# A change to a kernel

A Trainium2 kernel in Tile. Each change is traced through the code before it is run; then its result is given, and at the end why.

## The inputs

From the reference program:

~~~python
kernel_name = 'mk_prb_d1_jaxref_r4_d62a74'
_drawn_inputs = setup_inputs
def setup_inputs(seed: int=0):
    np.random.seed(seed)
    _w = jnp.asarray
    def _L0_attn_setup():
        import jax, jax.numpy as jnp
        import numpy as np
        B, N, D = (4, 1024, 256)
        H, F = (16, 64)
        HD = D // H
        EPS_ATTN = 1e-08
        EPS_LN = 1e-05
        def _layernorm(x, gamma, beta):
            mu = jnp.mean(x, axis=-1, keepdims=True)
            var = jnp.var(x, axis=-1, keepdims=True)
            return (x - mu) * jax.lax.rsqrt(var + EPS_LN) * gamma + beta
        key = jax.random.key(seed)
        ks = jax.random.split(key, 10)
        def kaiming(k, shape):
            fan_in = shape[1]
            return jax.random.normal(k, shape, jnp.float32) * jnp.sqrt(2.0 / fan_in)
        pm = jax.random.normal(ks[0], (H, HD, F), jnp.float32)
        return {'x': jax.random.normal(ks[1], (B, N, D), jnp.float32), 'proj': pm, 'w_qkv': kaiming(ks[2], (3 * D, D)), 'w_out': kaiming(ks[3], (D, D)), 'b_out': jnp.zeros((D,), jnp.float32), 'gamma': jnp.ones((D,), jnp.float32), 'beta': jnp.zeros((D,), jnp.float32), 'w1': kaiming(ks[4], (4 * D, D)), 'b1': jnp.zeros((4 * D,), jnp.float32), 'w2': kaiming(ks[5], (D, 4 * D)), 'b2': jnp.zeros((D,), jnp.float32)}
    _L0_attn_in = _L0_attn_setup()
    def _L0_ffn_setup():
        import jax, jax.numpy as jnp
        import numpy as np
        LN_EPS = 0.001
        EPS = 1e-05
        QB = 128.0
        def ste_round(x):
            return x + jax.lax.stop_gradient(jnp.round(x) - x)
        key = jax.random.key(seed)
        k1, k2 = jax.random.split(key)
        x = jax.random.normal(k1, (4, 2048, 256), dtype=jnp.float32)
        weight = jax.random.normal(k2, (256, 256), dtype=jnp.float32) * 0.02
        ln_gamma = jnp.ones((256,), dtype=jnp.float32)
        ln_beta = jnp.zeros((256,), dtype=jnp.float32)
        return {'x': x, 'weight': weight, 'ln_gamma': ln_gamma, 'ln_beta': ln_beta}
    _L0_ffn_in = _L0_ffn_setup()
    _d = {'L0_attn_x': _L0_attn_in['x'], 'L0_attn_proj': _L0_attn_in['proj'], 'L0_attn_w_qkv': _L0_attn_in['w_qkv'], 'L0_attn_w_out': _L0_attn_in['w_out'], 'L0_attn_b_out': _L0_attn_in['b_out'], 'L0_attn_gamma': _L0_attn_in['gamma'], 'L0_attn_beta': _L0_attn_in['beta'], 'L0_attn_w1': _L0_attn_in['w1'], 'L0_attn_b1': _L0_attn_in['b1'], 'L0_attn_w2': _L0_attn_in['w2'], 'L0_attn_b2': _L0_attn_in['b2'], 'L0_ffn_weight': _L0_ffn_in['weight'], 'L0_ffn_ln_gamma': _L0_ffn_in['ln_gamma'], 'L0_ffn_ln_beta': _L0_ffn_in['ln_beta']}
    _x0 = _d['L0_attn_x']
    _d['L0_attn_x'] = jax.random.normal(jax.random.fold_in(jax.random.key(seed), 1), (8, 2048, 256), dtype=_x0.dtype)
    del _x0
    return _d
def setup_inputs(seed=0):
    import zlib
    import numpy as np
    out = dict(_drawn_inputs(seed))
    spreads = {'L0_attn_b_out': (0.0, 0.1),
     'L0_attn_gamma': (1.0, 0.2),
     'L0_attn_beta': (0.0, 0.1),
     'L0_attn_b1': (0.0, 0.1),
     'L0_attn_b2': (0.0, 0.1),
     'L0_ffn_ln_gamma': (1.0, 0.6),
     'L0_ffn_ln_beta': (0.0, 0.73)}
    factors = {'L0_attn_proj': 8.607}
    for name, (base, spread) in spreads.items():
        noise = np.random.default_rng([zlib.crc32(name.encode()), seed]).standard_normal(out[name].shape)
        drawn = base * np.exp(spread * noise) if base else spread * noise
        out[name] = jnp.asarray(drawn.astype(out[name].dtype))
    for name, factor in factors.items():
        out[name] = (out[name] * factor).astype(out[name].dtype)
    return out
~~~

## The kernel

This version passes the check below.

~~~python
from contextlib import ExitStack
import concourse.bass as bass
import concourse.tile as tile
from concourse import bass_isa, mybir
from concourse._compat import with_exitstack
from concourse.masks import make_identity
F32 = mybir.dt.float32
FR = mybir.dt.float32r
AF = mybir.ActivationFunctionType
ALU = mybir.AluOpType
AX = mybir.AxisListType
P = 128
TB = 512
NT = TB // P
QB = 128.0
EPS_OUTER = 1e-5
EPS_ATTN_LN = 1e-5
EPS_FFN_LN = 1e-3
EPS_ATTN = 1e-8
EPS_QUANT = 1e-5
@with_exitstack
def tile_linear_attention_and_ternary_ffn(
    ctx: ExitStack,
    tc: tile.TileContext,
    x: bass.AP,
    proj: bass.AP,
    w_qkvT: bass.AP,
    w_outT: bass.AP,
    w1T: bass.AP,
    w2T: bass.AP,
    w_ffn: bass.AP,
    b_out: bass.AP,
    gamma: bass.AP,
    beta: bass.AP,
    b2: bass.AP,
    ln_gamma: bass.AP,
    ln_beta: bass.AP,
    gamma_c: bass.AP,
    beta_c: bass.AP,
    b1_c: bass.AP,
    ln_gamma_c: bass.AP,
    ln_beta_c: bass.AP,
    out: bass.AP,
    n_batch: int,
):
    nc = tc.nc
    T, D = x.shape
    H, HD, F = proj.shape
    NC = D // P
    NPAIR = H * F // P
    PPC = NPAIR // NC
    NF = w1T.shape[1] // P
    NB = T // TB
    BPB = NB // n_batch
    HD2 = 2 * HD
    const = ctx.enter_context(tc.tile_pool(name="const", bufs=1))
    small = ctx.enter_context(tc.tile_pool(name="small", bufs=4))
    dram = ctx.enter_context(tc.tile_pool(name="dram", bufs=3, space=bass.MemoryType.DRAM))
    dram1 = ctx.enter_context(tc.tile_pool(name="dram1", bufs=1, space=bass.MemoryType.DRAM))
    psum = ctx.enter_context(tc.tile_pool(name="psum", bufs=8, space=bass.MemoryType.PSUM))
    def bank(name):
        return psum.tile([P, TB], F32, tag="ps", name=name)
    x_v = x.rearrange("(n p t) d -> n p t d", p=P, t=NT)
    out_v = out.rearrange("(n p t) d -> n p t d", p=P, t=NT)
    def f32(t):
        return t.bitcast(F32)
    ident = const.tile([P, P], F32, name="ident")
    make_identity(nc, ident)
    nhalf = const.tile([P, NT], F32, name="nhalf")
    nc.vector.memset(nhalf, -0.5)
    eps_attn = const.tile([P, 1], F32, name="eps_attn")
    nc.vector.memset(eps_attn, EPS_ATTN)
    wq_s = const.tile([P, 2, NC, D], FR, name="wq_s")
    w1_s = const.tile([P, 2, NC, NF * P], FR, name="w1_s")
    w2_s = const.tile([P, 2, NF, D], FR, name="w2_s")
    wo_s = const.tile([P, NC, D], F32, name="wo_s")
    phi = const.tile([3 * HD2, NPAIR, P], FR, name="phi")
    mv1 = const.tile([P, NB, NT, 2], F32, name="mv1")
    rs1 = const.tile([P, NB, NT], F32, name="rs1")
    mv2 = const.tile([P, NB, NT, 2], F32, name="mv2")
    rs2 = const.tile([P, NB, NT], F32, name="rs2")
    kv_d = dram1.tile([n_batch, P, NPAIR, 2, HD2], F32, name="kv_d")
    g_c = const.tile([P, NC], F32, name="g_c")
    be_c = const.tile([P, NC], F32, name="be_c")
    b1_s = const.tile([P, NF], F32, name="b1_s")
    s_c = const.tile([P, NC], F32, name="s_c")
    o_c = const.tile([P, NC], F32, name="o_c")
    out_scale = const.tile([P, 1], F32, name="out_scale")
    wt = const.tile([P, NC, D], FR, name="wt")
    bo_r = const.tile([P, D], F32, name="bo_r")
    g_r = const.tile([P, D], F32, name="g_r")
    be_r = const.tile([P, D], F32, name="be_r")
    bb2_r = const.tile([P, D], F32, name="bb2_r")
    def row(r):
        return r.unsqueeze(1).to_broadcast([P, NT, D])
    def moments(src, mv, ts):
        st = small.tile([P, NT, 6], F32, tag="st", name="st", bufs=6)
        for t in ts:
            nc.vector.bn_stats(st[:, t, :], src[:, t, :])
        for t in ts:
            nc.vector.bn_aggr(mv[:, t, :], st[:, t, :])
    def scales(mv, rs, eps):
        nc.gpsimd.tensor_scalar(rs, mv[:, :, 1], eps, None, ALU.add)
        nc.gpsimd.tensor_tensor(rs, rs, nhalf, ALU.pow)
        nc.gpsimd.tensor_scalar(mv[:, :, 0], mv[:, :, 0], -1.0, None, ALU.mult)
    def normalize(eng, dst, src, mv, rs, ts):
        for t in ts:
            eng.tensor_scalar(
                dst[:, t, :], src[:, t, :], mv[:, t, 0:1], rs[:, t : t + 1], ALU.add, ALU.mult
            )
    def product(ps, lhs, rhs, start, stop):
        nc.tensor.matmul(ps, lhs[0], rhs[0], start=start, stop=False)
        nc.tensor.matmul(ps, lhs[0], rhs[1], start=False, stop=False)
        nc.tensor.matmul(ps, lhs[1], rhs[0], start=False, stop=stop)
    def transposed(src, c, name):
        ps = bank(name)
        for t in range(NT):
            nc.tensor.transpose(ps[:, t * P : (t + 1) * P], src[:, t, c * P : (c + 1) * P], ident)
        return ps
    def high(hi, ps):
        nc.scalar.copy(hi, ps)
    def low(lo, ps, hi):
        nc.vector.tensor_tensor(lo, ps, f32(hi), ALU.subtract)
    class Plan:
        def __init__(self):
            self.steps = []
        def at(self, time, step, *args):
            self.steps.append((time, len(self.steps), step, args))
        def run(self):
            for _, _, step, args in sorted(self.steps, key=lambda s: s[:2]):
                step(*args)
    def split_transposed(plan, pool, src, tag, name, times):
        xT = [None] * NC
        hold = {}
        def turn(c):
            xT[c] = pool.tile([P, 2, TB], FR, tag=tag, name=f"{name}_{c}")
            hold[c] = transposed(src(), c, f"ps_{name}_{c}")
            high(xT[c][:, 0, :], hold[c])
        for c in range(NC):
            plan.at(times[c][0], turn, c)
            plan.at(times[c][1], lambda c=c: low(xT[c][:, 1, :], hold.pop(c), xT[c][:, 0, :]))
        return xT
    def stacked(plan, pool, w, xT, tag, name, times):
        S = [None] * NC
        hold = {}
        def project(o):
            ps = bank(f"ps_{name}_{o}")
            os = slice(o * P, (o + 1) * P)
            for c in range(NC):
                product(
                    ps, (w[:, 0, c, os], w[:, 1, c, os]), (xT[c][:, 0, :], xT[c][:, 1, :]),
                    c == 0, c == NC - 1,
                )
            s = pool.tile([P, 2, TB], FR, tag=tag + "s", name=f"{name}s_{o}")
            high(s[:, 0, :], ps)
            hold[o] = ps, s
        def stack(o):
            ps, s = hold.pop(o)
            low(s[:, 1, :], ps, s[:, 0, :])
            d = dram.tile([2, P, TB], F32, tag=tag + "d", name=f"{name}d_{o}")
            nc.sync.dma_start(out=d.rearrange("s p n -> p s n"), in_=f32(s))
            S[o] = pool.tile([3 * HD2, PPC, TB], FR, tag=tag + "S", name=f"{name}S_{o}")
            for q, part in enumerate((0, 1, 0)):
                nc.sync.dma_start(
                    out=f32(S[o][q * HD2 : (q + 1) * HD2]),
                    in_=d[part].rearrange("(j p) n -> p j n", p=HD2),
                )
        for o in range(NC):
            plan.at(times[o][0], project, o)
            plan.at(times[o][1], stack, o)
        return S
    def features(plan, pool, make, keep, time, lag):
        hold = []
        def exponential():
            ps = make()
            e = pool.tile([P, TB], F32, tag="e", name="e", bufs=3)
            nc.scalar.activation(e, ps, AF.Relu, scale=-1.0)
            nc.scalar.activation(e, e, AF.Exp, scale=-1.0)
            hold.append((ps, e))
        def join():
            ps, e = hold.pop()
            nc.vector.scalar_tensor_tensor(keep(), ps, 0.0, e, ALU.max, ALU.add)
        plan.at(time, exponential)
        plan.at(time + lag, join)
    def cast(eng, dst, src):
        eng.tensor_scalar(dst, src, 1.0, 0.0, ALU.mult, ALU.add)
    with ExitStack() as first:
        pa = first.enter_context(tc.tile_pool(name="pa", bufs=2))
        pa1 = first.enter_context(tc.tile_pool(name="pa1", bufs=1))
        lg_r = pa1.tile([P, D], F32, name="lg_r")
        lb_r = pa1.tile([P, D], F32, name="lb_r")
        far_b = pa1.tile([P, NB], F32, name="far_b")
        v1 = []
        for i in range(2):
            v = pa1.tile([P, NT, H, 2, HD], F32, name=f"v1_{i}")
            nc.gpsimd.memset(v[:, :, :, 1, :].rearrange("p t h d -> p (t h) d"), 1.0)
            v1.append(v)
        kv_b = []
        for n in range(2):
            t = pa1.tile([P, NPAIR, 2, HD2], F32, name=f"kv_b{n}")
            nc.gpsimd.memset(t, 0.0)
            kv_b.append(t)
        xs = {}
        def load_a(i):
            xs[i] = pa.tile([P, NT, D], F32, tag="x", name=f"xa_{i}", bufs=3)
            nc.sync.dma_start(out=xs[i], in_=x_v[i])
        load_a(0)
        wk_s = pa1.tile([P, 2, NC, D], FR, name="wk_s")
        wv_s = pa1.tile([P, 2, NC, D], FR, name="wv_s")
        wqkv_v = w_qkvT.rearrange("(c p) o -> p c o", p=P)
        def weight(src, name):
            w = pa.tile([P, NC, D], F32, tag="w", name=name)
            nc.sync.dma_start(out=w, in_=src)
            return w
        def split_weight(dst, w):
            nc.vector.tensor_copy(dst[:, 0], w)
            nc.vector.tensor_tensor(dst[:, 1], w, f32(dst[:, 0]), ALU.subtract)
        wk_f = weight(wqkv_v[:, :, D : 2 * D], "wk_f")
        wv_f = weight(wqkv_v[:, :, 2 * D :], "wv_f")
        load_a(1)
        ph = pa1.tile([3 * HD2, NPAIR, P], F32, name="ph")
        nc.gpsimd.memset(ph, 0.0)
        proj_v = proj.rearrange("(r g) d f -> g d r f", g=2)
        for q in range(3):
            for g in range(2):
                nc.scalar.dma_start(
                    out=ph[q * HD2 + g * HD : q * HD2 + (g + 1) * HD, :, g * F : (g + 1) * F],
                    in_=proj_v[g],
                )
        for tile_, src in ((lg_r, ln_gamma), (lb_r, ln_beta)):
            nc.gpsimd.dma_start(out=tile_, in_=src.to_broadcast([P, D]))
        nc.gpsimd.dma_start(out=wo_s, in_=w_outT.rearrange("(c p) o -> p c o", p=P))
        for tile_, src in ((bo_r, b_out), (g_r, gamma), (be_r, beta), (bb2_r, b2)):
            nc.gpsimd.dma_start(out=tile_, in_=src.to_broadcast([P, D]))
        for tile_, src in (
            (g_c, gamma_c), (be_c, beta_c), (b1_s, b1_c), (s_c, ln_gamma_c), (o_c, ln_beta_c)
        ):
            nc.gpsimd.dma_start(out=tile_, in_=src)
        def first_weights():
            split_weight(wk_s, wk_f)
            split_weight(wv_s, wv_f)
            nc.vector.tensor_copy(phi, ph)
            nc.vector.tensor_tensor(
                phi[2 * HD2 :], ph[2 * HD2 :], f32(phi[2 * HD2 :]), ALU.subtract
            )
        w1_v = w1T.rearrange("(c p) o -> p c o", p=P)
        w2_v = w2T.rearrange("(c p) o -> p c o", p=P)
        NQ = NF * P // D
        def first_layer(q):
            cols = slice(q * D, (q + 1) * D)
            w = weight(w1_v[:, :, cols], f"w1_{q}")
            ps = bank(f"psb1_{q}")
            for f in range(D // P):
                for c in range(NC):
                    nc.tensor.matmul(
                        ps[:, f : f + 1], w[:, c, f * P : (f + 1) * P], be_c[:, c : c + 1],
                        start=(c == 0), stop=(c == NC - 1),
                    )
            fs = slice(q * D // P, (q + 1) * D // P)
            nc.vector.tensor_tensor(b1_s[:, fs], ps[:, : D // P], b1_s[:, fs], ALU.add)
            for c in range(NC):
                nc.vector.tensor_scalar(
                    w[:, c, :], w[:, c, :], g_c[:, c : c + 1], None, ALU.mult
                )
            nc.vector.tensor_copy(w1_s[:, 0, :, cols], w)
            nc.vector.tensor_tensor(
                w1_s[:, 1, :, cols], w, f32(w1_s[:, 0, :, cols]), ALU.subtract
            )
        def second_layer(q):
            rows = slice(q * NC, (q + 1) * NC)
            w = weight(w2_v[:, rows, :], f"w2_{q}")
            nc.vector.tensor_copy(w2_s[:, 0, rows, :], w)
            nc.vector.tensor_tensor(
                w2_s[:, 1, rows, :], w, f32(w2_s[:, 0, rows, :]), ALU.subtract
            )
        mean_w = const.tile([P, 1], F32, name="mean_w")
        def ternary():
            w = weight(w_ffn.rearrange("(c p) o -> p c o", p=P), "wf")
            mag = small.tile([P, 1], F32, tag="s1", name="mag")
            nc.vector.tensor_reduce(mag, w, AX.XY, ALU.add, apply_absolute_value=True)
            mag_all = const.tile([P, 1], F32, name="mag_all")
            nc.gpsimd.partition_all_reduce(mag_all, mag, P, bass_isa.ReduceOp.add)
            nc.vector.tensor_scalar(mean_w, mag_all, 1.0 / (D * D), None, ALU.mult)
            inv_w = small.tile([P, 1], F32, tag="s2", name="inv_w")
            nc.vector.tensor_scalar(inv_w, mean_w, EPS_QUANT, None, ALU.add)
            nc.vector.reciprocal(inv_w, inv_w)
            under = pa.tile([P, NC, D], F32, tag="w", name="under")
            nc.vector.tensor_scalar(under, w, inv_w, -0.5, ALU.mult, ALU.is_lt)
            nc.vector.tensor_scalar(w, w, inv_w, 0.5, ALU.mult, ALU.is_gt)
            nc.vector.tensor_tensor(wt, w, under, ALU.subtract)
        xns, xhs, Ts, Ss, kfs, pskv, acc = {}, {}, {}, {}, {}, {}, {}
        def norms_a(plan, i):
            def begin():
                xns[i] = pa.tile([P, NT, D], F32, tag="xn", name=f"xna_{i}")
            mv, rs = mv1[:, i], rs1[:, i]
            for t in range(NT):
                plan.at(2.0 + 0.5 * t, lambda t=t: moments(xs[i], mv, [t]))
            plan.at(4.1, scales, mv, rs, EPS_OUTER)
            plan.at(5.2, begin)
            for t in range(NT):
                plan.at(
                    5.3 + 0.5 * t, lambda t=t: normalize(nc.gpsimd, xns[i], xs[i], mv, rs, [t])
                )
                plan.at(7.5 + 0.9 * t, lambda t=t: moments(xns[i], mv2[:, i], [t]))
            plan.at(10.9, scales, mv2[:, i], rs2[:, i], EPS_FFN_LN)
            plan.at(10.9, xs.pop, i)
        def scaled(plan, i):
            def begin():
                xhs[i] = pa.tile([P, NT, D], F32, tag="xh", name=f"xha_{i}")
                normalize(nc.gpsimd, xhs[i], xns[i], mv2[:, i], rs2[:, i], range(NT))
            plan.at(0.1, begin)
            plan.at(
                7.6, lambda: nc.gpsimd.tensor_tensor(xhs[i], xhs[i], row(lg_r), ALU.mult)
            )
            plan.at(
                9.9, lambda: nc.gpsimd.tensor_tensor(xhs[i], xhs[i], row(lb_r), ALU.add)
            )
        def largest(plan, i):
            plan.at(
                1.7,
                lambda: nc.vector.tensor_reduce(
                    far_b[:, i : i + 1], xhs.pop(i), AX.XY, ALU.max, apply_absolute_value=True
                ),
            )
        def keys_and_values(plan, i):
            xT = split_transposed(
                plan, pa, lambda: xns[i], "xT", f"xTa_{i}", ((0.0, 0.8), (0.5, 1.3))
            )
            Ss[i] = stacked(plan, pa, wk_s, xT, "k", f"k_{i}", ((2.4, 4.3), (4.3, 6.2)))
            v = v1[i % 2]
            def values(t0):
                ps = bank(f"psv_{i}_{t0}")
                for t in range(t0, t0 + 2):
                    ts = slice(t * P, (t + 1) * P)
                    for c in range(NC):
                        product(
                            ps[:, (t - t0) * D : (t - t0 + 1) * D],
                            (xT[c][:, 0, ts], xT[c][:, 1, ts]), (wv_s[:, 0, c, :], wv_s[:, 1, c, :]),
                            c == 0, c == NC - 1,
                        )
                nc.scalar.copy(
                    v[:, t0 : t0 + 2, :, 0, :],
                    ps.rearrange("p (t h d) -> p t h d", t=2, h=H),
                )
            plan.at(6.2, values, 0)
            plan.at(8.0, values, 2)
            plan.at(9.0, xns.pop, i)
        def key_features(plan, i):
            kfs[i] = {}
            for n in range(NC * NT):
                A, t = divmod(n, NT)
                def make(A=A, t=t):
                    ps = bank(f"pskf_{i}_{t}_{A}")
                    for j in range(PPC):
                        nc.tensor.matmul(
                            ps[:, j * P : (j + 1) * P], Ss[i][A][:, j, t * P : (t + 1) * P],
                            phi[:, A * PPC + j, :], start=True, stop=True,
                        )
                    return ps
                def keep(A=A, t=t):
                    f = pa.tile([P, TB], F32, tag="kf", name=f"kf_{i}_{A}_{t}", bufs=12)
                    kfs[i][A, t] = f
                    return f
                features(plan, pa, make, keep, 0.9 + 1.35 * n, 1.6)
            plan.at(10.4, Ss.pop, i)
        W = NC * 2 * F
        def kv_sum(i, A):
            if A == 0:
                pskv[i] = bank(f"pskv_{i}")
            ps, v = pskv[i], v1[i % 2]
            for g in range(2):
                for t in range(NT):
                    for j in range(PPC):
                        nc.tensor.matmul(
                            ps[j * HD2 : (j + 1) * HD2, (A * 2 + g) * F : (A * 2 + g + 1) * F],
                            v[:, t, (A * PPC + j) * 2 + g].rearrange("p s d -> p (s d)"),
                            kfs[i][A, t][:, j * P + g * F : j * P + (g + 1) * F],
                            start=(t == 0), stop=(t == NT - 1),
                        )
        def kv_keep(i):
            b = i // BPB
            ps = pskv.pop(i)
            kfs.pop(i)
            if i % BPB == 0:
                acc[b] = pa.tile([P, W], F32, tag="acc", name=f"acc_{b}")
                nc.vector.tensor_copy(acc[b], ps[:, :W])
            else:
                nc.vector.tensor_tensor(acc[b], ps[:, :W], acc[b], ALU.add)
        def kv_turn(b):
            a = acc.pop(b)
            ps = bank(f"psT_kv_{b}")
            for A in range(NC):
                nc.tensor.transpose(ps[:, A * P : (A + 1) * P], a[:, A * P : (A + 1) * P], ident)
            pv = ps[:, : NC * P].rearrange("p (r s d) -> p r s d", s=2, d=HD)
            for g in range(2):
                rows, cols = slice(g * F, (g + 1) * F), slice(g * HD, (g + 1) * HD)
                nc.scalar.copy(kv_b[b % 2][rows, :, :, cols], pv[rows])
            nc.sync.dma_start(out=kv_d[b], in_=kv_b[b % 2])
        for n in range(-2, NB + 1):
            plan = Plan()
            if n >= 0 and n + 3 < NB or n == -1:
                plan.at(0.0, load_a, n + 3)
            if 0 <= n + 2 < NB:
                norms_a(plan, n + 2)
            if 0 <= n + 1 < NB:
                scaled(plan, n + 1)
                keys_and_values(plan, n + 1)
            if 0 <= n < NB:
                largest(plan, n)
                key_features(plan, n)
                plan.at(9.5, kv_sum, n, 0)
            if 0 <= n - 1:
                plan.at(1.2, kv_sum, n - 1, 1)
                plan.at(2.2, kv_keep, n - 1)
                if n % BPB == 0:
                    plan.at(3.0, kv_turn, n // BPB - 1)
            if n == -2:
                plan.at(4.0, first_weights)
            if n == 1:
                plan.at(6.0, ternary)
                plan.at(
                    11.0, lambda: nc.gpsimd.tensor_tensor(bb2_r, bb2_r, be_r, ALU.add)
                )
            if n == 2:
                plan.at(6.0, lambda: split_weight(wq_s, weight(wqkv_v[:, :, :D], "wq_f")))
            if 3 <= n < 3 + NQ:
                plan.at(6.0, first_layer, n - 3)
            if 3 + NQ <= n < 3 + NQ + NF // NC:
                plan.at(6.0, second_layer, n - 3 - NQ)
            plan.run()
        far = small.tile([P, 1], F32, tag="s3", name="far")
        nc.vector.tensor_reduce(far, far_b, AX.X, ALU.max)
        far_all = const.tile([P, 1], F32, name="far_all")
        nc.gpsimd.partition_all_reduce(far_all, far, P, bass_isa.ReduceOp.max)
        inv_far = small.tile([P, 1], F32, tag="s4", name="inv_far")
        nc.vector.reciprocal(inv_far, far_all)
        nc.vector.tensor_scalar(s_c, s_c, QB, inv_far, ALU.mult, ALU.mult)
        nc.vector.tensor_scalar(o_c, o_c, QB, inv_far, ALU.mult, ALU.mult)
        nc.vector.tensor_scalar(out_scale, far_all, mean_w, 1.0 / QB, ALU.mult, ALU.mult)
    pb = ctx.enter_context(tc.tile_pool(name="pb", bufs=2))
    xs, xns, kvs, Ss, aTs, r1s, x1s, x1Ts, hTs, r2s = ({} for _ in range(10))
    def token_pair(ps):
        return ps.rearrange("p (t d) -> p t d", t=2)
    def load_b(i):
        xs[i] = pb.tile([P, NT, D], F32, tag="x", name=f"xb_{i}", bufs=3)
        nc.sync.dma_start(out=xs[i], in_=x_v[i])
    def load_kv(b):
        kvs[b] = pb.tile([P, NPAIR, 2, HD2], F32, tag="kv", name=f"kvb_{b}")
        nc.sync.dma_start(out=kvs[b], in_=kv_d[b])
    def queries(plan, i):
        def begin():
            xns[i] = pb.tile([P, NT, D], F32, tag="xn", name=f"xnb_{i}")
            normalize(nc.gpsimd, xns[i], xs[i], mv1[:, i], rs1[:, i], range(NT))
        plan.at(10.0, begin)
        xT = split_transposed(
            plan, pb, lambda: xns[i], "xT", f"xTb_{i}", ((13.3, 14.2), (13.7, 14.5))
        )
        Ss[i] = stacked(plan, pb, wq_s, xT, "q", f"q_{i}", ((21.1, 22.6), (22.4, 24.2)))
    def second_branch(plan, i):
        hold = {}
        xq = [None] * NC
        def begin():
            hold["xh"] = pb.tile([P, NT, D], F32, tag="xh", name=f"xhb_{i}", bufs=1)
            normalize(nc.gpsimd, hold["xh"], xns[i], mv2[:, i], rs2[:, i], range(NT))
            nc.gpsimd.tensor_tensor(xns[i], xns[i], row(bo_r), ALU.add)
            nc.gpsimd.tensor_tensor(xs[i], xs[i], row(be_r), ALU.add)
        def turn(c):
            a = pb.tile([P, TB], F32, tag="h", name=f"xqa_{i}_{c}")
            nc.scalar.activation(
                a, transposed(hold["xh"], c, f"psTq_{i}_{c}"), AF.Identity,
                bias=o_c[:, c : c + 1], scale=s_c[:, c : c + 1],
            )
            hold[c] = a
        def clip(c):
            a = hold[c]
            nc.vector.tensor_scalar(a, a, QB - EPS_QUANT, -QB + EPS_QUANT, ALU.min, ALU.max)
            xq[c] = pb.tile([P, 2, TB], FR, tag="xq", name=f"xq_{i}_{c}")
            nc.scalar.copy(xq[c][:, 0, :], a)
        def rest(c):
            a = hold.pop(c)
            nc.vector.tensor_tensor(xq[c][:, 1, :], a, f32(xq[c][:, 0, :]), ALU.subtract)
        def multiply(t0):
            ps = bank(f"psy_{i}_{t0}")
            for t in range(t0, t0 + 2):
                for c in range(NC):
                    for h in range(2):
                        nc.tensor.matmul(
                            ps[:, (t - t0) * D : (t - t0 + 1) * D],
                            xq[c][:, h, t * P : (t + 1) * P], wt[:, c, :],
                            start=(c == 0 and h == 0), stop=(c == NC - 1 and h == 1),
                        )
            hold["y", t0] = ps
        def add(t0):
            nc.vector.scalar_tensor_tensor(
                xs[i][:, t0 : t0 + 2, :], token_pair(hold.pop(("y", t0))), out_scale,
                xs[i][:, t0 : t0 + 2, :], ALU.mult, ALU.add,
            )
        plan.at(0.2, begin)
        for c in range(NC):
            plan.at(14.1 + 0.4 * c, turn, c)
            plan.at((16.7, 17.0)[c], clip, c)
            plan.at((17.6, 21.4)[c], rest, c)
        for t0 in range(0, NT, 2):
            plan.at(23.7 + 0.9 * t0 / 2, multiply, t0)
            plan.at(26.6 + 0.9 * t0 / 2, add, t0)
    def attention(plan, i):
        kv = kvs[i // BPB]
        aT = aTs[i] = [None] * NC
        hold = {}
        for c in range(NC):
            for j in range(PPC):
                def make(c=c, j=j):
                    ps = bank(f"psqf_{i}_{c}_{j}")
                    nc.tensor.matmul(
                        ps, phi[:, c * PPC + j, :], Ss[i][c][:, j, :], start=True, stop=True
                    )
                    return ps
                def keep(c=c, j=j):
                    f = pb.tile([P, TB], F32, tag="qf", name=f"qf_{i}_{c}_{j}", bufs=8)
                    hold[c, j] = f
                    return f
                features(plan, pb, make, keep, 1.5 + 1.05 * (c * PPC + j), 1.6)
            def attend(c=c):
                both = []
                for s in (1, 0):
                    ps = bank(f"psa_{i}_{c}_{s}")
                    for j in range(PPC):
                        nc.tensor.matmul(
                            ps[j * HD2 : (j + 1) * HD2, :], kv[:, c * PPC + j, s, :],
                            hold[c, j], start=True, stop=True,
                        )
                    both.append(ps)
                hold[c] = both
            def invert(c=c):
                den, num = hold[c]
                z = pb.tile([P, TB], F32, tag="z", name=f"z_{i}_{c}")
                nc.scalar.activation(z, den, AF.Ln, bias=eps_attn)
                nc.scalar.activation(z, z, AF.Exp, scale=-1.0)
                hold[c] = den, num, z
            def divide(c=c):
                den, num, z = hold.pop(c)
                u = pb.tile([P, TB], F32, tag="u", name=f"u_{i}_{c}")
                nc.vector.scalar_tensor_tensor(u, den, EPS_ATTN, z, ALU.add, ALU.mult)
                nc.vector.scalar_tensor_tensor(u, u, 2.0, z, ALU.subtract, ALU.mult)
                aT[c] = pb.tile([P, TB], F32, tag="aT", name=f"aT_{i}_{c}")
                nc.vector.tensor_tensor(aT[c], num, u, ALU.mult)
            plan.at(7.5 + 4.1 * c, attend)
            plan.at((9.9, 12.5)[c], invert)
            plan.at((11.4, 14.0)[c], divide)
        plan.at(1.4, nc.scalar.preload_act_table_set, "natural_log_exp_and_others")
        plan.at(20.0, nc.scalar.preload_act_table_set, "gelu_and_others")
        plan.at(14.9, Ss.pop, i)
    def out_proj(plan, i):
        hold = {}
        def multiply(t0):
            if t0 == 0:
                r1s[i] = pb.tile([P, NT, D], F32, tag="xh", name=f"r1_{i}", bufs=1)
                hold["mv"] = small.tile([P, NT, 2], F32, tag="mv", name=f"mvo_{i}")
                hold["rs"] = small.tile([P, NT], F32, tag="rs", name=f"rso_{i}")
            ps = bank(f"pso_{i}_{t0}")
            for t in range(t0, t0 + 2):
                for c in range(NC):
                    nc.tensor.matmul(
                        ps[:, (t - t0) * D : (t - t0 + 1) * D],
                        aTs[i][c][:, t * P : (t + 1) * P], wo_s[:, c, :],
                        start=(c == 0), stop=(c == NC - 1),
                    )
            hold[t0] = ps
        def add(t0):
            nc.vector.tensor_tensor(
                r1s[i][:, t0 : t0 + 2, :], xns[i][:, t0 : t0 + 2, :], token_pair(hold.pop(t0)),
                ALU.subtract,
            )
            moments(r1s[i], hold["mv"], (t0, t0 + 1))
        def norm():
            normalize(nc.vector, r1s[i], r1s[i], hold["mv"], hold["rs"], range(NT))
        def residual():
            x1s[i] = pb.tile([P, NT, D], F32, tag="x1", name=f"x1_{i}", bufs=1)
            r1 = r1s.pop(i)
            nc.gpsimd.tensor_tensor(x1s[i], r1, row(g_r), ALU.mult)
            nc.gpsimd.tensor_tensor(x1s[i], x1s[i], row(bb2_r), ALU.add)
        for t0 in range(0, NT, 2):
            plan.at(16.4 + 1.7 * t0 / 2, multiply, t0)
            plan.at(18.3 + 1.7 * t0 / 2, add, t0)
        plan.at(20.1, aTs.pop, i)
        plan.at(20.9, lambda: scales(hold["mv"], hold["rs"], EPS_ATTN_LN))
        plan.at(22.8, norm)
        x1Ts[i] = split_transposed(
            plan, pb, lambda: r1s[i], "xT", f"x1T_{i}", ((25.2, 26.1), (25.6, 26.5))
        )
        plan.at(36.3, residual)
    def ff_in(plan, i):
        hT = hTs[i] = [None] * NF
        hold = {}
        def multiply(f):
            x1T = x1Ts[i]
            ps = bank(f"psh_{i}_{f}")
            fs = slice(f * P, (f + 1) * P)
            for c in range(NC):
                product(
                    ps, (w1_s[:, 0, c, fs], w1_s[:, 1, c, fs]), (x1T[c][:, 0, :], x1T[c][:, 1, :]),
                    c == 0, c == NC - 1,
                )
            h = pb.tile([P, TB], F32, tag="h", name=f"h_{i}_{f}")
            nc.scalar.activation(h, ps, AF.Gelu, bias=b1_s[:, f : f + 1])
            hT[f] = pb.tile([P, 2, TB], FR, tag="hT", name=f"hT_{i}_{f}", bufs=NF)
            cast(nc.gpsimd, hT[f][:, 0, :], h)
            hold[f] = h
        def rest(f):
            nc.vector.tensor_tensor(
                hT[f][:, 1, :], hold.pop(f), f32(hT[f][:, 0, :]), ALU.subtract
            )
        for f in range(NF):
            plan.at(26.8 + 1.3 * f, multiply, f)
            plan.at(29.3 + 1.3 * f, rest, f)
        plan.at(36.2, x1Ts.pop, i)
    def ff_out(plan, i):
        hold = {}
        def multiply(t, f):
            t0 = t - t % 2
            if f == 0 and t == t0:
                hold[t0] = bank(f"psf_{i}_{t0}")
            ts = slice(t * P, (t + 1) * P)
            hT = hTs[i][f]
            product(
                hold[t0][:, (t - t0) * D : (t - t0 + 1) * D], (hT[:, 0, ts], hT[:, 1, ts]),
                (w2_s[:, 0, f, :], w2_s[:, 1, f, :]), f == 0, f == NF - 1,
            )
        def add(t0):
            if t0 == 0:
                r2s[i] = pb.tile([P, NT, D], F32, tag="r2", name=f"r2_{i}", bufs=1)
                hold["mv"] = small.tile([P, NT, 2], F32, tag="mv", name=f"mvf_{i}")
                hold["rs"] = small.tile([P, NT], F32, tag="rs", name=f"rsf_{i}")
            nc.vector.tensor_tensor(
                r2s[i][:, t0 : t0 + 2, :], token_pair(hold.pop(t0)), x1s[i][:, t0 : t0 + 2, :],
                ALU.add,
            )
            moments(r2s[i], hold["mv"], (t0, t0 + 1))
        def norm():
            scales(hold["mv"], hold["rs"], EPS_ATTN_LN)
        def last(ts):
            r2, mv, rs = r2s[i], hold["mv"], hold["rs"]
            for t in ts:
                nc.vector.scalar_tensor_tensor(
                    r2[:, t, :], r2[:, t, :], mv[:, t, 0:1], g_r, ALU.add, ALU.mult
                )
            for t in ts:
                nc.vector.scalar_tensor_tensor(
                    r2[:, t, :], r2[:, t, :], rs[:, t : t + 1], xs[i][:, t, :], ALU.mult, ALU.add
                )
        def store():
            nc.sync.dma_start(out=out_v[i], in_=r2s.pop(i))
            xs.pop(i)
        for t in range(NT):
            for f in range(NF):
                k = t * NF + f
                plan.at(0.47 * k + (3.7 if k >= 24 else 0) + (3.5 if k >= 28 else 0), multiply, t, f)
        plan.at(8.0, add, 0)
        plan.at(28.4, add, 2)
        plan.at(24.2, hTs.pop, i)
        plan.at(29.0, norm)
        for t0 in range(0, NT, 2):
            plan.at(31.4 + 2.0 * t0 / 2, last, (t0, t0 + 1))
        plan.at(34.0, store)
    load_b(0)
    for i in range(-1, NB + 1):
        plan = Plan()
        if i + 2 < NB:
            plan.at(34.5, load_b, i + 2) if i >= 0 else plan.at(0.0, load_b, 1)
        if 0 <= i + 1 < NB:
            queries(plan, i + 1)
            if (i + 1) % BPB == 0:
                plan.at(30.0, load_kv, (i + 1) // BPB)
        if 0 <= i < NB:
            attention(plan, i)
            second_branch(plan, i)
            out_proj(plan, i)
            ff_in(plan, i)
        if 0 <= i - 1:
            ff_out(plan, i - 1)
        plan.run()
def kernel(**inputs):
    import numpy as np
    import concourse.bacc as bacc
    from concourse.bass_utils import run_bass_kernel_spmd
    given = {k: np.asarray(v) for k, v in inputs.items()}
    a = {k[len("L0_attn_") :]: v for k, v in given.items() if k.startswith("L0_attn_")}
    f = {k[len("L0_ffn_") :]: v for k, v in given.items() if k.startswith("L0_ffn_")}
    shape = a["x"].shape
    def row(v):
        return v.reshape(1, -1)
    def column(v):
        return v.reshape(-1, 128).T
    laid_out = {
        "x": a["x"].reshape(-1, shape[-1]),
        "proj": a["proj"],
        "w_qkvT": a["w_qkv"].T,
        "w_outT": a["w_out"].T,
        "w1T": a["w1"].T,
        "w2T": a["w2"].T,
        "w_ffn": f["weight"],
        "b_out": row(a["b_out"]),
        "gamma": row(a["gamma"]),
        "beta": row(a["beta"]),
        "b2": row(a["b2"]),
        "ln_gamma": row(f["ln_gamma"]),
        "ln_beta": row(f["ln_beta"]),
        "gamma_c": column(a["gamma"]),
        "beta_c": column(a["beta"]),
        "b1_c": column(a["b1"]),
        "ln_gamma_c": column(f["ln_gamma"]),
        "ln_beta_c": column(f["ln_beta"]),
    }
    nc = bacc.Bacc("TRN2", target_bir_lowering=False, num_devices=1)
    arrays, args = {}, []
    for name, v in laid_out.items():
        arrays[f"in_{name}"] = np.ascontiguousarray(v)
        args.append(nc.dram_tensor(f"in_{name}", v.shape, F32, kind="ExternalInput").ap())
    args.append(nc.dram_tensor("out_0", laid_out["x"].shape, F32, kind="ExternalOutput").ap())
    with tile.TileContext(nc, schedule_with_timeline_sim=True) as tc:
        with tc.manual_schedule():
            tile_linear_attention_and_ternary_ffn(tc, *args, n_batch=shape[0])
    r = run_bass_kernel_spmd(nc, [arrays], core_ids=[0])
    return r.results[0]["out_0"].reshape(shape)
~~~

## The check

Each version is built for the chip and then run in the instruction-level simulator with its race detector on. The run must end, and the outputs must be finite and agree with the reference within bounds. A version can fail by a data race, a semaphore race, a deadlock, NaN or inf, wrong values, a read of memory that it has not written, or a refusal by the build. The simulator fills memory that was never written with NaN and refuses most reads of bytes that still belong to an earlier tile. Tile gives a tile its slot at its first write; tiles of one tag take their slots in the order in which the code first writes them, while other ready work may be reordered; a deadlock over slots is found when the kernel is built. The race detector takes semaphore waits and drains, with what follows from them, as order. Queue order serves between TensorE's matmuls and transposes, except in the row-tile case below; on another engine it does not order a compute instruction's write after an earlier compute instruction's read, whatever the distance. It also counts as data races, when nothing orders them, two engines on one PSUM bank and 32-partition quadrant, reads included; two matmuls from different row tiles of one tiling mode into one bank and quadrant; and two Pool instructions in which different Q7 cores both read or both write the same 16 partitions, the cores being counted from each operand's start partition. A wait on an engine's compute instruction covers its earlier compute instructions. Most reads of SBUF or PSUM bytes last written under another tensor's name are refused, padding included.

## Change 1, to the kernel above

~~~diff
--- before.py
+++ after.py
@@ -246,9 +246,8 @@
         w1_v = w1T.rearrange("(c p) o -> p c o", p=P)
         w2_v = w2T.rearrange("(c p) o -> p c o", p=P)
         NQ = NF * P // D
-        def first_layer(q):
+        def first_layer(q, w):
             cols = slice(q * D, (q + 1) * D)
-            w = weight(w1_v[:, :, cols], f"w1_{q}")
             ps = bank(f"psb1_{q}")
             for f in range(D // P):
                 for c in range(NC):
@@ -266,16 +265,14 @@
             nc.vector.tensor_tensor(
                 w1_s[:, 1, :, cols], w, f32(w1_s[:, 0, :, cols]), ALU.subtract
             )
-        def second_layer(q):
+        def second_layer(q, w):
             rows = slice(q * NC, (q + 1) * NC)
-            w = weight(w2_v[:, rows, :], f"w2_{q}")
             nc.vector.tensor_copy(w2_s[:, 0, rows, :], w)
             nc.vector.tensor_tensor(
                 w2_s[:, 1, rows, :], w, f32(w2_s[:, 0, rows, :]), ALU.subtract
             )
         mean_w = const.tile([P, 1], F32, name="mean_w")
-        def ternary():
-            w = weight(w_ffn.rearrange("(c p) o -> p c o", p=P), "wf")
+        def ternary(w):
             mag = small.tile([P, 1], F32, tag="s1", name="mag")
             nc.vector.tensor_reduce(mag, w, AX.XY, ALU.add, apply_absolute_value=True)
             mag_all = const.tile([P, 1], F32, name="mag_all")
@@ -284,7 +281,7 @@
             inv_w = small.tile([P, 1], F32, tag="s2", name="inv_w")
             nc.vector.tensor_scalar(inv_w, mean_w, EPS_QUANT, None, ALU.add)
             nc.vector.reciprocal(inv_w, inv_w)
-            under = pa.tile([P, NC, D], F32, tag="w", name="under")
+            under = pa1.tile([P, NC, D], F32, name="under")
             nc.vector.tensor_scalar(under, w, inv_w, -0.5, ALU.mult, ALU.is_lt)
             nc.vector.tensor_scalar(w, w, inv_w, 0.5, ALU.mult, ALU.is_gt)
             nc.vector.tensor_tensor(wt, w, under, ALU.subtract)
@@ -293,15 +290,16 @@
             def begin():
                 xns[i] = pa.tile([P, NT, D], F32, tag="xn", name=f"xna_{i}")
             mv, rs = mv1[:, i], rs1[:, i]
-            for t in range(NT):
-                plan.at(2.0 + 0.5 * t, lambda t=t: moments(xs[i], mv, [t]))
+            for t in range(0, NT, 2):
+                plan.at(2.0 + 0.5 * t, lambda t=t: moments(xs[i], mv, (t, t + 1)))
             plan.at(4.1, scales, mv, rs, EPS_OUTER)
             plan.at(5.2, begin)
             for t in range(NT):
                 plan.at(
                     5.3 + 0.5 * t, lambda t=t: normalize(nc.gpsimd, xns[i], xs[i], mv, rs, [t])
                 )
-                plan.at(7.5 + 0.9 * t, lambda t=t: moments(xns[i], mv2[:, i], [t]))
+            for t in range(0, NT, 2):
+                plan.at(7.5 + 0.9 * t, lambda t=t: moments(xns[i], mv2[:, i], (t, t + 1)))
             plan.at(10.9, scales, mv2[:, i], rs2[:, i], EPS_FFN_LN)
             plan.at(10.9, xs.pop, i)
         def scaled(plan, i):
@@ -396,6 +394,18 @@
                 rows, cols = slice(g * F, (g + 1) * F), slice(g * HD, (g + 1) * HD)
                 nc.scalar.copy(kv_b[b % 2][rows, :, :, cols], pv[rows])
             nc.sync.dma_start(out=kv_d[b], in_=kv_b[b % 2])
+        later = [
+            [ternary, w_ffn.rearrange("(c p) o -> p c o", p=P), "wf"],
+            [lambda w: split_weight(wq_s, w), wqkv_v[:, :, :D], "wq_f"],
+        ]
+        for q in range(NQ):
+            later.append(
+                [lambda w, q=q: first_layer(q, w), w1_v[:, :, q * D : (q + 1) * D], f"w1_{q}"]
+            )
+        for q in range(NF // NC):
+            later.append(
+                [lambda w, q=q: second_layer(q, w), w2_v[:, q * NC : (q + 1) * NC, :], f"w2_{q}"]
+            )
         for n in range(-2, NB + 1):
             plan = Plan()
             if n >= 0 and n + 3 < NB or n == -1:
@@ -410,23 +420,20 @@
                 key_features(plan, n)
                 plan.at(9.5, kv_sum, n, 0)
             if 0 <= n - 1:
-                plan.at(1.2, kv_sum, n - 1, 1)
-                plan.at(2.2, kv_keep, n - 1)
+                plan.at(3.8, kv_sum, n - 1, 1)
+                plan.at(5.2, kv_keep, n - 1)
                 if n % BPB == 0:
-                    plan.at(3.0, kv_turn, n // BPB - 1)
+                    plan.at(6.1, kv_turn, n // BPB - 1)
             if n == -2:
-                plan.at(4.0, first_weights)
+                plan.at(11.5, first_weights)
             if n == 1:
-                plan.at(6.0, ternary)
                 plan.at(
                     11.0, lambda: nc.gpsimd.tensor_tensor(bb2_r, bb2_r, be_r, ALU.add)
                 )
-            if n == 2:
-                plan.at(6.0, lambda: split_weight(wq_s, weight(wqkv_v[:, :, :D], "wq_f")))
-            if 3 <= n < 3 + NQ:
-                plan.at(6.0, first_layer, n - 3)
-            if 3 + NQ <= n < 3 + NQ + NF // NC:
-                plan.at(6.0, second_layer, n - 3 - NQ)
+            if 0 <= n < len(later):
+                plan.at(5.0, lambda n=n: later[n].append(weight(later[n][1], later[n][2])))
+            if 0 <= n - 1 < len(later):
+                plan.at(6.5, lambda n=n: later[n - 1][0](later[n - 1][3]))
             plan.run()
         far = small.tile([P, 1], F32, tag="s3", name="far")
         nc.vector.tensor_reduce(far, far_b, AX.X, ALU.max)
~~~

### Trace

1. The diff, hunk by hunk.
 - `first_layer`, `second_layer` and `ternary` take `w` as an argument instead of loading it (pool `pa`, tag `w`, 2 slots).
 - `under` moves from `pa` tag `w` to `pa1`, 2048 bytes per partition.
 - `norms_a` takes `moments` for two `t` at a time (tag `st`, 6 slots; `mv1`, `mv2`).
 - A list `later` of [function, source, name] appears.
 - `kv_sum(n-1, 1)` moves 1.2 to 3.8, `kv_keep` 2.2 to 5.2, `kv_turn` 3.0 to 6.1 (PSUM tag `ps`, `v1`, `kf`, `acc`, `kv_b`).
 - `first_weights` moves 4.0 to 11.5.
 - Weight loads run at 5.0 of trip n, their uses at 6.5 of trip n+1.

2. Constants: T = 16384, NB = 32, BPB = 4, NC = 2, NPAIR = 8, PPC = 4, NF = 8, NQ = 4. `later` has 1 + 1 + 4 + 4 = 10 entries. Loads run at n = 0..9, uses at n = 1..10, all within n up to 32. At n = 0, `later[0].append(weight(...))` makes index 3; at n = 1, `later[0][3]` exists. The lambdas bind `q=q` and `n=n`, so no late binding. Old q values were 0..3 for each layer, and the new ones match. The names `wqkv_v`, `w1_v`, `w2_v` are defined earlier.

3. Do two slots of tag `w` suffice? First writes in order: wk_f, wv_f, wf (n=0), wq_f (n=1, 5.0), w1_0 (n=2, 5.0), and so on. wf and wq_f take the slots of wk_f and wv_f, last read in `first_weights` at n = -2. w1_0 at n = 2 needs wf's slot; `ternary` finished with it at n = 1, 6.5, earlier in the code. In the middle, w1_3 (entry 5, n = 5) needs entry 3, used at n = 4, 6.5. The last, entry 9 at n = 9, needs entry 7, used at n = 8. Had `under` stayed in tag `w`, it would have been a third live tile beside wf and wq_f; it is in `pa1` now, under its own name with one allocation. That closes the deadlock question.

4. Space for `under`. Phase one per partition: const about 53 KiB; `pa` = x 12288 + w 4096 + xn 8192 + xh 8192 + xT 8192 + ks 8192 + kS 16384 + e 6144 + kf 24576 + acc 2048 = 98304; `pa1` with `under` about 37000. About 186 KiB against the roughly 208 KiB that the Trainium skill's page on SBUF gives as usable. It fits.

5. `moments` with (t, t+1). Steps at 2.0 and 3.0 for xs, `scales` at 4.1; steps at 7.5 and 9.3 for xns, `scales` at 10.9. Are the xns rows written by then? `normalize` runs at 5.3, 5.8, 6.3, 6.8, all before 7.5. All four rows of `mv` are covered: (0,1), (2,3). Each `bn_aggr` reads `st[:, t, :]` of the same tile just written. `xns.pop` at 9.0 is for i = n+1, while the 9.3 step uses i = n+2, so no missing key. Four `st` tiles per trip instead of eight.

6. `first_weights` at 11.5 of n = -2. First readers: `project(0)` of i = 0 at 2.4 of n = -1 reads `wk_s`; `values` at 6.2 reads `wv_s`; `phi` is read at n = 0. All come later in the code. DVE work before 11.5 at n = -2 is only moments, which need x and Pool results; none needs `wk_s`. No cycle.

7. `kv_sum(n-1, 1)` at 3.8 against `v1`. It reads `v1[(n-1) % 2]`, the buffer that `values` for i = n+1 rewrites at 6.2 and 8.0. Does the move cross that write? 3.8 is before 6.2, so the read still comes first in code order, and Tile makes the copy wait for it. A move past 6.2 would have summed wrong values; this one does not.

8. `kf`, 12 slots, 8 tiles a trip, first written at joins 2.5 + 1.35m. Tile m of trip n follows by twelve tile m+4 of trip n-2 (m below 4), or tile m-4 of trip n-1 (m at least 4). The former are A = 1 tiles, read at 3.8 of trip n-1, long before. The latter are A = 0 tiles, read at 9.5 of trip n-1. At 3.8 of trip n only the tile of join 2.5 is new. No wait on a later reader. `kfs.pop(n-1)` in `kv_keep` at 5.2 follows 3.8.

9. PSUM: `pskv` now lives from 9.5 to 5.2 of the next trip. Is there a trip where eight banks are held? Others: turns 0.0–0.8 and 0.5–1.3; projects 2.4–4.3 and 4.3–6.2; features 0.9–2.5, 2.25–3.85, 3.6–5.2, 4.95–6.55, 6.3–7.9 and on. At 4.95: pskv, project 1, two features, four banks. Near 6.2–6.5: project 1 until 6.2, values, kv_turn, two features, psb1, at most about six. The next tile after pskv by eight is project 1 at 4.3, which matters only for strict rotation. In the unchanged second half `psf_{i}_2` is held from 7.52 to 28.4 across far more than eight banks, so slots come from those free. Even with rotation, PE at 4.3 would wait for `kv_keep`, whose DVE predecessors (join at 5.2) need only the exponential at 3.6. No cycle.

10. `kv_keep` then `kv_turn`: n = 4 gives keep(3) at 5.2, turn(0) at 6.1; n = 5 makes acc[1] by the `i % BPB == 0` branch. The last, n = 32, runs kv_sum(31,1), keep, turn(7). ACT copies at 6.1 wait for PE transposes, which wait for DVE at 5.2, which waits for PE at 3.8: acyclic. `kv_b` halves alternate, so one is rewritten two batches later.

11. Sync queue. `stack(1)` at 6.2 loads S into slots still read by the feature at 10.35, so later DMAs stall until then. The weight load at 5.0 and `kv_d` store at 6.1 stand before it. `stack(0)` at 4.3 waits for PE at 4.95, which needs neither. The weight is now used a trip later, so DVE does not wait on that queue.

12. `ternary` at 6.5 of n = 1: DVE reduce, Pool all-reduce, DVE again. Pool work before it (normalize 5.3 to 6.3) needs only moments already issued on DVE; normalize at 6.8 follows, and DVE moments at 9.3 wait for it. No cycle. `mean_w` is ready before `out_scale`. `first_layer` still reads `be_c` raw and updates `b1_s` once for each q.

13. Weighing: operations and values are unchanged, only their times move. The riskiest access is `kv_sum(n-1, 1)` at 3.8, reading a `v1` buffer rewritten in the same trip; `plan.at(6.2, values, 0)` keeps the write later. The weight slots close by `under` leaving tag `w`. The forecast is a pass.

Verdict before the run: it passes the check (chance of passing: 93 in 100).

### Result

The version passed the check.

## Why change 1 passed

A near version deadlocked:

~~~text
DeadlockException: Deadlock detected!
Tile e_752 (needed by I-753, InstActivation from kernel.py::177) is waiting for a slot of tag 'e' (without tag= or offset=, a tile's tag is its name) of pool 'pa' (bufs=3); all of that tag's slots are held by e_660, e_699, e_728.
Tile under_710 (needed by I-711, InstTensorScalarPtr from kernel.py::285) is waiting for a slot of tag 'w' of pool 'pa' (bufs=2); all of that tag's slots are held by wf_399, wq_f_663.
Tile k_2S_1_675 (needed by I-676, InstDMACopy from kernel.py::164) is waiting for a slot of tag 'kS' of pool 'pa' (bufs=2); all of that tag's slots are held by k_1S_1_409, k_2S_0_642.
[cut]
~~~

From that version to this one:

~~~diff
--- before.py
+++ after.py
@@ -282,5 +282,5 @@
             nc.vector.tensor_scalar(inv_w, mean_w, EPS_QUANT, None, ALU.add)
             nc.vector.reciprocal(inv_w, inv_w)
-            under = pa.tile([P, NC, D], F32, tag="w", name="under")
+            under = pa1.tile([P, NC, D], F32, name="under")
             nc.vector.tensor_scalar(under, w, inv_w, -0.5, ALU.mult, ALU.is_lt)
             nc.vector.tensor_scalar(w, w, inv_w, 0.5, ALU.mult, ALU.is_gt)
~~~

The place that could most easily have broken is tag `w` of pool `pa`, which has two slots. Every weight in the list `later` is now loaded one trip before its use. `wf` loads at 5.0 of n = 0 and `wq_f` at 5.0 of n = 1. `ternary(wf)` runs at 6.5 of n = 1, when both slots are taken.

The line that keeps it right is `under = pa1.tile([P, NC, D], F32, name="under")`, which gives `under` its own slot.

The near version took `under` from tag `w`. Its message says that `under_710`, needed by I-711, waits while the slots are held by `wf_399` and `wq_f_663`. `wf` is still read after `under` is first written, by `nc.vector.tensor_scalar(w, w, inv_w, 0.5, ...)` and the subtraction into `wt`. `wq_f` is read by `split_weight` at 6.5 of n = 2, later on the same Vector engine. Neither slot could come free. The waits on tags `e` and `kS` are likely consequences.

In the kernel before the change, `under` shared tag `w` safely: `wf` loaded inside `ternary` at n = 1 and `wq_f` only at n = 2, so two tiles were live.

The rule, from the message and the code: a first write waits for a free slot of its tag, and where `tc.manual_schedule()` keeps each engine in the order written, as here, a slot whose remaining readers come after that write on the same engine cannot come free for it.

The trace in hindsight. Step 3 decided it: it ran the two slots of tag `w` through the loads and uses, and said that `under` in tag `w` "would have been a third live tile beside wf and wq_f". The near version's message names exactly those two holders. Recounted and agreeing: 10 entries in `later`, 98304 bytes for `pa`, the twelve-slot `kf` turnover, and project 1 at 4.3 as the eighth bank after `pskv`. Step 4 gave rounded sums for the `const` and `pa1` pools; the printed `const` tiles come to about 52 KiB, a little under its 53, which does not change that the tiles fit. The result settles for the build and the simulator the doubts over space, bank lifetimes and the `v1` rewrite at 6.2; a chip run was not run.

To carry over. When a load is moved a trip ahead of its use, count the tiles of its tag that are live at the use, scratch tiles of the same tag included, against `bufs`, and check whether every holder's last reader comes after the waiting write on the same engine.
